# A change to a kernel

A Trainium2 kernel in Tile for eight cores. Each change is traced through the code before it is run; then its result is given, and at the end why.

## The inputs

From the reference program:

~~~python
kernel_name = 'mk_decoder_preln_d1_seqx_r4_a1b0ee'
~~~

The reference program's inputs, by name, type and shape, before any split over the cores:

~~~text
x: bfloat16 [4, 1024, 256]
ctx_1024: bfloat16 [4, 64, 256]
L0_attn_W_in: bfloat16 [256, 1024]
L0_attn_dw_kernel: bfloat16 [4, 512]
L0_attn_pw_kernel: bfloat16 [512, 512]
L0_attn_conv_bias: bfloat16 [512]
L0_attn_W_x: bfloat16 [512, 32]
L0_attn_W_dt: bfloat16 [16, 512]
L0_attn_b_dt: bfloat16 [512]
L0_attn_A_log: bfloat16 [512, 8]
L0_attn_D: bfloat16 [512]
L0_attn_W_out: bfloat16 [512, 256]
L0_xattn_Wq: bfloat16 [256, 1024]
L0_xattn_Wk: bfloat16 [256, 1024]
L0_xattn_Wv: bfloat16 [256, 1024]
L0_xattn_Wo: bfloat16 [1024, 256]
L0_xattn_bo: bfloat16 [256]
L0_ffn_wr: bfloat16 [256, 8]
L0_ffn_br: bfloat16 [8]
L0_ffn_w1: bfloat16 [8, 256, 1024]
L0_ffn_b1: bfloat16 [8, 1024]
L0_ffn_w2: bfloat16 [8, 1024, 256]
L0_ffn_b2: bfloat16 [8, 256]
~~~

## The kernel

This version passes the check below. Parts that the changes do not touch are left out, as marked.

~~~python
import concourse.bass as bass
from concourse import mybir
from concourse.libnrt import (
    PhysicalAddress,
    get_dma_mask_from_physical,
    logical_to_physical_core_id,
)
dt = mybir.dt
AF = mybir.ActivationFunctionType
OP = mybir.AluOpType
AX = mybir.AxisListType
ENG = mybir.EngineType
f32, f32r, bf16, f16, i32, u32 = dt.float32, dt.float32r, dt.bfloat16, dt.float16, dt.int32, dt.uint32
NARM = 512
NE = 8
NS = 704
NO = 3
BLK = [(0, 512), (512, 256), (768, 256)]
ROW0 = [0, 2, 3]
NB = len(BLK)
def input_shard_spec():
    b = ("core_a", "core_b")
# ... lines 23 to 32 left out
    }
def route(arm, src, dst):
    node = arm.node_id_4
    base = (arm.logical - arm.logical % 8) % 128
    ph = logical_to_physical_core_id(base + dst, node)
    me = logical_to_physical_core_id(base + src, node)
    mask = get_dma_mask_from_physical(me, ph)
    pa = PhysicalAddress.from_phys(ph, node_id=node)
    return dict(pid=pa.pnc, routing_id=pa.rid, dma_engine_mask=mask), bin(mask).count("1")
def kernel(tc, ins, outs):
# ... lines 43 to 47 left out
    ):
        xp_own = X.tile([32, 2, 512], f32, name="xp_own", offset=57344)
        xp_peer = X.tile([32, 2, 512], f32, name="xp_peer", offset=61440)
        yx = [K.tile([128, 4, ln // 2], f32r, name=f"yx{i}") for i, (_, ln) in enumerate(BLK)]
        gat = [nc.dram_tensor(f"gat_dram{i}", [8, 128, 256], bf16, kind="Internal") for i in range(4)]
        fin = K.tile([128, 4, 256], bf16, name="fin")
# ... lines 54 to 59 left out
def body(tc, nc, ins, out, K, X, cc, xp_own, xp_peer, yx, gat, fin):
    V, S, G, T, D = nc.vector, nc.scalar, nc.gpsimd, nc.tensor, nc.sync
    x, ctx = ins["x"], ins["ctx_1024"]
    Win, dw, pw = ins["L0_attn_W_in"], ins["L0_attn_dw_kernel"], ins["L0_attn_pw_kernel"]
    xb = X.tile([128, 8, 256], bf16, name="xb", offset=0)
    xv = x[0].rearrange("(t p) d -> p t d", p=128)
    winx = X.tile([128, 2, 512], bf16, name="winx", offset=4096)
    pwb = X.tile([128, 4, 256], bf16, name="pwb", offset=6144)
    dwr = X.tile([4, 512], bf16, name="dwr", offset=51200)
# ... lines 69 to 73 left out
    wxb = X.tile([128, 2, 32], bf16, name="wxb", offset=49408)
# ... lines 75 to 77 left out
    wzb = X.tile([128, 2, 256], bf16, name="wzb", offset=48128)
    D.dma_start(wzb[:], Win[:, bass.ds(half * 256 + 512, 256)].rearrange("(c p) e -> p c e", p=128))
    wdtb = X.tile([16, 256], bf16, name="wdtb", offset=50688)
    D.dma_start(wdtb[:], ins["L0_attn_W_dt"][:, :])
    vecb = K.tile([128, 3, 2], bf16, name="vecb")
    for i, n in enumerate(("L0_attn_conv_bias", "L0_attn_b_dt", "L0_attn_D")):
        D.dma_start(vecb[:, i, :], ins[n].rearrange("(c p) -> p c", p=128))
    alb = K.tile([128, 2, 8], bf16, name="alb")
    D.dma_start(alb[:], ins["L0_attn_A_log"].rearrange("(c p) n -> p c n", p=128))
    idf = K.tile([128, 128], f32, name="idf")
    G.memset(idf[:], 0.0)
    G.affine_select(out=idf[:], in_=idf[:], pattern=[[-1, 128]], compare_op=OP.not_equal, fill=1.0, base=0, channel_multiplier=1)
    idb = K.tile([128, 128], bf16, name="idb")
    S.copy(idb[:], idf[:])
    idr = K.tile([128, 128], f32r, name="idr")
    S.copy(idr[:], idf[:])
    onesr = K.tile([1, 128], bf16, name="onesr")
    V.memset(onesr[:], 1.0)
    epsb = K.tile([128, 1], f32, name="epsb")
    V.memset(epsb[:], 1e-5)
    zeros = K.tile([128, 512], bf16, name="zeros")
    V.memset(zeros[:], 0.0)
    mhalf = K.tile([128, 1], f32, name="mhalf")
    V.memset(mhalf[:], -0.5)
    xres = K.tile([128, 4, 256], bf16, name="xres")
    x2 = K.tile([128, 4, 256], f32, name="x2")
    l3b = K.tile([128, 4, 256], bf16, name="l3b")
    lg = K.tile([128, 4, 8], f32, name="lg")
    w1 = [None] * NE
    w2 = [None] * NE
    ENGS = {ENG.Activation, ENG.PE, ENG.DVE, ENG.Pool}
# ... lines 109 to 115 left out
    ):
        def sc_tile(shape, dtype=f32):
            return PC.tile(shape, dtype, name="pc", tag="pc")
        def pb_tile(shape, dtype=f32):
            return PD.tile(shape, dtype, name="pb", tag="pb")
        def pq_tile(shape, dtype=f32):
            return PM.tile(shape, dtype, name="mm", tag="mm")
        def py_tile(m, shape, dtype=f32):
            return PY.tile(shape, dtype, name=f"py{m}", tag=f"py{m}")
        turn = [0]
        def mm_tile(shape, dtype=f32):
            turn[0] += 1
            k = turn[0] % 8
            if k in (0, 2, 4):
                return pb_tile(shape, dtype)
            if k in (1, 5):
                return pq_tile(shape, dtype)
            if k == 3:
                return sc_tile(shape, dtype)
            return py_tile(0 if k == 6 else 1, shape, dtype)
        KT = X.tile([128, 8, 128], f32r, name="KT", offset=77824)
        VT = X.tile([128, 8, 128], bf16, name="VT", offset=81920)
        uT = X.tile([128, 2, 1027], f32r, name="uT", offset=28672)
        Pk = X.tile([128, 4, 4, 256], f32r, name="Pk", offset=12288)
        winT = X.tile([128, 4, 256], f32r, name="winT", offset=8192)
        Gw = X.tile([128, 2, 4, 256], f32r, name="Gw", offset=37888)
        xc, sz, delta = (
            [X.tile([128, 2, 512], dtype, name=f"{nm}{tb}", offset=o + 12288 * tb) for tb in range(2)]
            for nm, dtype, o in (("xc", f32r, 98304), ("sz", f32, 102400), ("delta", f32, 106496))
        )
        dwf = K.tile([128, 4, 4], f32, name="dwf")
        wx = X.tile([128, 2, 32], f32r, name="wx", offset=49152)
        wz = X.tile([128, 2, 256], f32r, name="wz", offset=46080)
        wdt = X.tile([16, 256], f32r, name="wdt", offset=49664)
        vec = C.tile([128, 3, 2], f32, name="vec")
        An = C.tile([128, 2, 8], f32, name="An")
        dD = C.tile([128, 2, 128], f32r, name="dD")
        bts = C.tile([128, 2, 4, 8], f32, name="bts")
        xds = C.tile([128, 2, 512], f32r, name="xds")
        hlast = C.tile([128, 2, 8, 1], f32, name="hlast")
        def pk(c, k, e):
            if e == "v":
                V.tensor_scalar(Pk[:, c, k, :], pwb[:, c, :], dwf[:, c, k : k + 1], None, op0=OP.mult)
            elif e == "s":
                S.activation(Pk[:, c, k, :], pwb[:, c, :], AF.Copy, scale=dwf[:, c, k : k + 1])
            else:
                G.tensor_scalar(Pk[:, c, k, :], pwb[:, c, :], dwf[:, c, k : k + 1], None, op0=OP.mult)
        us = {}
        def ln_rows(tb):
            st = R.tile([128, 4, 6], f32, name="st")
            mv = R.tile([128, 4, 2], f32, name="mv")
            for t in range(4):
                V.bn_stats(st[:, t, :], xb[:, tb * 4 + t, :])
                V.bn_aggr(mv[:, t, :], st[:, t, :])
            rs = R.tile([128, 4], f32, name="rs")
            S.activation(rs[:], mv[:, :, 1], AF.Sqrt, bias=epsb[:], scale=1.0)
            V.reciprocal(rs[:], rs[:])
            u = us[tb] = X.tile([128, 4, 256], f32r, name="u", bufs=2, offset=52224)
            for t in range(4):
                V.tensor_scalar(u[:, t, :], xb[:, tb * 4 + t, :], mv[:, t, 0:1], rs[:, t : t + 1], op0=OP.subtract, op1=OP.mult)
        def ln_T0(tb):
            for c in range(2):
                pt = mm_tile([128, 512])
                for t in range(4):
                    T.matmul(pt[:, t * 128 : (t + 1) * 128], us[tb][:, t, c * 128 : (c + 1) * 128], idr[:], start=True, stop=True)
                (S.copy if c else V.tensor_copy)(uT[:, c, 3 + tb * 512 : 3 + tb * 512 + 512], pt[:])
        def conv(tb, m):
            pc = mm_tile([128, 512])
            i = 0
            for c in range(2):
                for k in range(4):
                    T.matmul(pc[:], Gw[:, c, k, m * 128 : (m + 1) * 128], uT[:, c, tb * 512 + k : tb * 512 + k + 512], start=i == 0, stop=i == 7)
                    i += 1
            S.activation(xc[tb][:, m, :], pc[:], AF.Silu, bias=vec[:, 0, m : m + 1])
        def xdbl(tb):
            px = mm_tile([32, 512])
            for c in range(2):
                T.matmul(px[:], wx[:, c, :], xc[tb][:, c, :], start=c == 0, stop=c == 1)
            V.tensor_copy(xp_own[:, tb, :], px[:])
            for arm in tc.SwitchCoreId([ENG.Pool], n=NARM):
                r = arm.logical % 8
                to, n = route(arm, r, r ^ 1)
                cc.remote_dma(xp_peer[:, tb, :], xp_own[:, tb, :], remote_sem=cc.sems[tb], **to)
            cc.wait_inc(cc.sems[tb], n, acquire=[xp_peer[:, tb, :]])
        def zgate(tb, m):
            pz = mm_tile([128, 512])
            for c in range(2):
                T.matmul(pz[:], wz[:, c, m * 128 : (m + 1) * 128], uT[:, c, 3 + tb * 512 : 3 + tb * 512 + 512], start=c == 0, stop=c == 1)
            S.activation(sz[tb][:, m, :], pz[:], AF.Silu)
        def softplus(tb):
            V.tensor_add(xds[0:32, tb, :], xp_own[:, tb, :], xp_peer[:, tb, :])
            for m in range(2):
                pd = mm_tile([128, 512])
                T.matmul(pd[:], wdt[:, m * 128 : (m + 1) * 128], xds[0:16, tb, :], start=True, stop=True)
                S.activation(delta[tb][:, m, :], pd[:], AF.Softplus, bias=vec[:, 1, m : m + 1])
            pbt = mm_tile([128, 4, 8])
            for t in range(4):
                T.matmul(pbt[:, t, :], xds[:, tb, t * 128 : (t + 1) * 128], idr[:, 16:24], start=True, stop=True)
            V.tensor_copy(bts[:, tb], pbt[:])
        steps = [(b, n, m) for b in range(NB) for n in range(8) for m in range(2)]
        NK = len(steps)
        dus = {}
        bd, cbc, pbs, dAs, hs, hcs, pys, duT = {}, {}, {}, {}, {}, {}, {}, {}
        def span(b):
            t0, ln = BLK[b]
            return (t0 // 512, slice(t0 % 512, t0 % 512 + ln)), ln, ln // 128
        def do_du(b):
            (tb, ts), ln, _ = span(b)
            dus[b] = X.tile([128, 2, 512], f32r, name="du", offset=30720)
            duT[b] = X.tile([128, 4, 256], f32r, name="duT", bufs=2, offset=34816)
            for m in range(2):
                V.tensor_mul(dus[b][:, m, :ln], delta[tb][:, m, ts], xc[tb][:, m, ts].bitcast(f32))
        def do_du_T(b):
            du = dus[b]
            for t2 in range(BLK[b][1] // 256):
                pt = pq_tile([128, 512])
                for t in range(2):
                    for m in range(2):
                        o = (t2 * 2 + t) * 128
                        T.matmul(pt[:, (t * 2 + m) * 128 : (t * 2 + m + 1) * 128], du[:, m, o : o + 128], idr[:], start=True, stop=True)
                (V.tensor_copy if b == 0 and t2 else S.copy)(duT[b][:, t2 * 2 : t2 * 2 + 2, :], pt[:])
        def bcol(b, n):
            t0, ln = BLK[b]
            tb, q = divmod(t0 // 128, 4)
            return bts[:, tb, q : q + ln // 128, n : n + 1]
        def do_bd(b, n, eng):
            nt = span(b)[2]
            d = bd[b, n] = X.tile([128, 4, 128], f32r, name="bd", bufs=3, offset=0)
            if eng is S:
                for t in range(nt):
                    S.activation(d[:, t, :], idf[:], AF.Copy, scale=bcol(b, n)[:, t, :])
                return
            eng.tensor_tensor(
                d[:, :nt, :],
                idf[:].unsqueeze(1).to_broadcast([128, nt, 128]),
                bcol(b, n).to_broadcast([128, nt, 128]),
                op=OP.mult,
            )
        def do_cbc(b, n):
            t0, ln = BLK[b]
            pc = sc_tile([128, 512])
            T.matmul(pc[:, :ln], idr[:, 24 + n : 25 + n].to_broadcast([128, 128]), xds[:, t0 // 512, t0 % 512 : t0 % 512 + ln], start=True, stop=True)
            c = cbc[b, n] = X.tile([128, 512], f32, name="cbc", bufs=3, offset=43008)
            S.copy(c[:, :ln], pc[:, :ln])
        def do_dbu(k):
            b, n, m = steps[k]
            pb = pbs[k] = pb_tile([128, 512])
            for t in range(span(b)[2]):
                T.matmul(pb[:, t * 128 : (t + 1) * 128], duT[b][:, t, m * 128 : (m + 1) * 128], bd[b, n][:, t, :], start=True, stop=True)
        def do_dA(k):
            b, n, m = steps[k]
            (tb, ts), ln, _ = span(b)
            dA = dAs[k] = X.tile([128, 512], f32, name="dA", bufs=4, offset=6144)
            S.activation(dA[:, :ln], delta[tb][:, m, ts], AF.Exp, scale=An[:, m, n : n + 1])
        def do_scan(k):
            b, n, m = steps[k]
            ln = BLK[b][1]
            h = hs[k] = X.tile([128, 512], f32, name="h", bufs=4, offset=14336)
            init = 0.0 if b == 0 else hlast[:, m, n, :]
            V.tensor_tensor_scan(h[:, :ln], dAs[k][:, :ln], pbs[k][:, :ln], init, op0=OP.mult, op1=OP.add)
        def do_hc(k, eng):
            b, n, m = steps[k]
            ln = BLK[b][1]
            hc = hcs[k] = X.tile([128, 512], f32r, name="hc", bufs=4, offset=22528)
            eng.tensor_tensor(hc[:, :ln], hs[k][:, :ln], cbc[b, n][:, :ln], op=OP.mult)
            if b < NB - 1:
                eng.tensor_copy(hlast[:, m, n, :], hs[k][:, ln - 1 : ln])
        def do_acc(k):
            b, n, m = steps[k]
            ln = BLK[b][1]
            if n == 0:
                pys[b, m] = py_tile(m, [128, 512])
            T.matmul(pys[b, m][:, :ln], idr[:], hcs[k][:, :ln], start=n == 0, stop=False)
            T.matmul(pys[b, m][:, :ln], zeros[:, 0:128], zeros[:, :ln], start=False, stop=False)
        def finish(b, m):
# ... lines 291 to 293 left out
            yg = R.tile([128, 512], f32r, name="yg")
# ... lines 295 to 303 left out
            if m == 1:
                cc.wait_inc(cc.sems[6 + b], 2 * (n1 + n2), acquire=[yx[b][:]], expected_ns=3500)
        with tc.manual_schedule(engines=ENGS):
            G.memset(uT[:, :, 0:3].bitcast(f32), 0.0)
# ... lines 308 to 365 left out
        ctxb = K.tile([64, 256], bf16, name="ctxb")
        D.dma_start(ctxb[:], ctx[0])
        wkb = X.tile([128, 2, 1024], bf16, name="wkb", offset=65536)
        D.dma_start(wkb[:], ins["L0_xattn_Wk"].rearrange("(c p) e -> p c e", p=128))
        wqb = X.tile([128, 2, 1024], bf16, name="wqb", offset=69632)
        D.dma_start(wqb[:], ins["L0_xattn_Wq"].rearrange("(c p) e -> p c e", p=128))
        wvb = X.tile([128, 2, 1024], bf16, name="wvb", offset=73728)
        D.dma_start(wvb[:], ins["L0_xattn_Wv"].rearrange("(c p) e -> p c e", p=128))
        wob = X.tile([128, 8, 256], bf16, name="wob", offset=92160)
        D.dma_start(wob[:], ins["L0_xattn_Wo"].rearrange("(c p) e -> p c e", p=128))
        wo2b = X.tile([128, 4, 256], bf16, name="wo2b", offset=96256)
        D.dma_start(wo2b[:], ins["L0_attn_W_out"].rearrange("(c p) e -> p c e", p=128))
        for b, (t0, ln) in enumerate(BLK):
# ... lines 379 to 382 left out
        bob = K.tile([1, 256], bf16, name="bob")
        D.dma_start(bob[:], ins["L0_xattn_bo"].rearrange("(o e) -> o e", o=1))
        wrb = K.tile([128, 2, 8], bf16, name="wrb")
        D.dma_start(wrb[:], ins["L0_ffn_wr"].rearrange("(c p) e -> p c e", p=128))
        brb = K.tile([1, 8], bf16, name="brb")
        D.dma_start(brb[:], ins["L0_ffn_br"].rearrange("(o e) -> o e", o=1))
        b1b = K.tile([128, 1024], bf16, name="b1b")
        G.memset(b1b[:], 0.0)
        D.dma_start(b1b[0:8, :], ins["L0_ffn_b1"][:, :])
        b2b = K.tile([8, 256], bf16, name="b2b")
        D.dma_start(b2b[:], ins["L0_ffn_b2"][:, :])
        def load_w1(e):
            w1[e] = X.tile([128, 2, 1024], bf16, name=f"w1_{e}", offset=49152 + 4096 * e)
            D.dma_start(w1[e][:], ins["L0_ffn_w1"][e].rearrange("(c p) f -> p c f", p=128))
        def load_w2(e):
            w2[e] = X.tile([128, 8, 256], bf16, name=f"w2_{e}", offset=81920 + 4096 * e if e < 7 else 122880)
            D.dma_start(w2[e][:], ins["L0_ffn_w2"][e].rearrange("(k p) d -> p k d", p=128))
        for e in range(4):
            load_w1(e)
        wout = K.tile([128, 4, 256], f32r, name="wout")
        Mq = K.tile([128, 2, 1024], f32r, name="Mq")
        VW = K.tile([128, 8, 256], bf16, name="VW")
        wrr = K.tile([128, 2, 8], f32r, name="wrr")
        cT = K.tile([128, 2, 64], bf16, name="cT")
        def prep_attn():
            wqT = X.tile([128, 8, 256], f32r, name="wqT", offset=83968)
            pt = pq_tile([128, 2, 64], bf16)
            for c in range(2):
                T.transpose(pt[:, c, :], ctxb[:, c * 128 : (c + 1) * 128], idb[0:64, 0:64])
            yield
            S.copy(cT[:], pt[:])
            todo = []
            def kv(w, dst):
                pk = pq_tile([128, 8, 64])
                for j in range(8):
                    for c in range(2):
                        T.matmul(pk[:, j, :], w[:, c, j * 128 : (j + 1) * 128], cT[:, c, :], start=c == 0, stop=c == 1)
                def evac():
                    S.copy(dst[0:64, :, 0:64], pk[0:64])
                    S.copy(dst[64:128, :, 64:128], pk[64:128])
                return evac
            def qt(j2):
                pq = pq_tile([128, 2, 256], bf16)
                for j in range(2):
                    for c in range(2):
                        jj = j2 * 2 + j
                        T.transpose(pq[:, j, c * 128 : (c + 1) * 128], wqb[:, c, jj * 128 : (jj + 1) * 128], idb[:])
                return lambda: S.mul(wqT[:, j2 * 2 : j2 * 2 + 2, :], pq[:], 0.125)
            def mq(c, j2):
                pm = pq_tile([128, 512])
                for j in range(4):
                    jj = j2 * 4 + j
                    T.matmul(pm[:, j * 128 : (j + 1) * 128], wqT[:, jj, c * 128 : (c + 1) * 128], KT[:, jj, :], start=True, stop=True)
                return lambda: S.copy(Mq[:, c, j2 * 512 : (j2 + 1) * 512], pm[:])
            def vw(j2):
                pv = pq_tile([128, 2, 256])
                for j in range(2):
                    T.matmul(pv[:, j, :], VT[:, j2 * 2 + j, :], wob[:, j2 * 2 + j, :], start=True, stop=True)
                return lambda: S.copy(VW[:, j2 * 2 : j2 * 2 + 2, :], pv[:])
            work = [lambda j=j: qt(j) for j in range(2)] + [lambda: kv(wkb, KT), lambda: kv(wvb, VT)]
            work += [lambda j=j: qt(j) for j in range(2, 4)]
            work += [lambda j=j, c=c: mq(c, j) for j in range(2) for c in range(2)] + [lambda j=j: vw(j) for j in range(4)]
            last = None
            for w in work:
                nxt = w()
                if last:
                    last()
                last = nxt
                yield
            last()
            S.copy(wout[:], wo2b[:])
            S.copy(wrr[:], wrb[:])
            yield
        def rstd(src, mv, rs, st, tail):
            V.bn_stats(st[:], src)
            V.bn_aggr(mv[:], st[:])
            if tail:
                V.tensor_scalar(rs[:], mv[:, 1:2], 1e-5, None, op0=OP.add)
                G.tensor_tensor(rs[:], rs[:], mhalf[:], op=OP.pow)
                return
            S.activation(rs[:], mv[:, 1:2], AF.Ln, bias=epsb[:], scale=1.0)
            S.activation(rs[:], rs[:], AF.Exp, scale=-0.5)
        def post(tb, tk, tile):
            i = ROW0[tb] + tk
            p1 = tile([128, 256])
            for c in range(4):
                T.matmul(p1[:], yx[tb][:, c, tk * 128 : (tk + 1) * 128], wout[:, c, :], start=c == 0, stop=c == 3)
            yield
            x1 = R.tile([128, 256], f32, name="x1")
            adds[i] = V.tensor_add(x1[:], p1[:], xres[:, i, :])
            st = R.tile([128, 6], f32, name="st2")
            mv = R.tile([128, 2], f32, name="mv2")
            rs = R.tile([128, 1], f32, name="rs2")
            rstd(x1[:], mv, rs, st, tb == NB - 1)
            yield
            l2 = R.tile([128, 256], f32r, name="l2")
            V.tensor_scalar(l2[:], x1[:], mv[:, 0:1], rs[:], op0=OP.subtract, op1=OP.mult)
            pt = tile([128, 2, 128])
            for c in range(2):
                T.matmul(pt[:, c, :], l2[:, c * 128 : (c + 1) * 128], idr[:], start=True, stop=True)
            lT = R.tile([128, 2, 128], f32r, name="l2T")
            S.copy(lT[:], pt[:])
            yield
            ex = R.tile([128, 16, 64], bf16, name="ex")
            mx = R.tile([128, 16], f32, name="mx")
            su = R.tile([128, 16], f32, name="su")
            sub = R.tile([128, 16], bf16, name="sub")
            for hf in range(2):
                hh = slice(hf * 8, hf * 8 + 8)
                ps = tile([128, 8, 64])
                for c in range(2):
                    T.matmul(ps[:], lT[:, c, :], Mq[:, c, hf * 512 : (hf + 1) * 512], start=c == 0, stop=c == 1)
                yield
                V.tensor_reduce(mx[:, hh], ps[:], axis=AX.X, op=OP.max)
                sm = R.tile([128, 8, 64], f32, name="sm")
                V.tensor_tensor(sm[:], ps[:], mx[:, hh].unsqueeze(2).to_broadcast([128, 8, 64]), op=OP.subtract)
                S.activation(ex[:, hh, :], sm[:], AF.Exp)
            yield
            pa = tile([128, 8, 128], bf16)
            aT = R.tile([128, 8, 128], bf16, name="aT")
            for hf in range(2):
                hh = slice(hf * 8, hf * 8 + 8)
                V.tensor_reduce(su[:, hh], ex[:, hh, :], axis=AX.X, op=OP.add)
                with nc.allow_low_precision("softmax weights are bf16"):
                    V.reciprocal(sub[:, hh], su[:, hh])
                V.tensor_tensor(ex[:, hh, :], ex[:, hh, :], sub[:, hh].unsqueeze(2).to_broadcast([128, 8, 64]), op=OP.mult)
# ... lines 509 to 513 left out
            for j in range(8):
                T.matmul(po[:], aT[:, j, :], VW[:, j, :], start=j == 0, stop=False)
            T.matmul(po[:], onesr[:], bob[:], start=False, stop=True)
            yield
            V.tensor_add(x2[:, i, :], po[:], x1[:])
            rstd(x2[:, i, :], mv, rs, st, tb == NB - 1)
            yield
            l3 = R.tile([128, 256], f32r, name="l3")
            V.tensor_scalar(l3[:], x2[:, i, :], mv[:, 0:1], rs[:], op0=OP.subtract, op1=OP.mult)
            pt = tile([128, 2, 128])
            for c in range(2):
                T.matmul(pt[:, c, :], l3[:, c * 128 : (c + 1) * 128], idr[:], start=True, stop=True)
            l3T = R.tile([128, 2, 128], f32r, name="l3T")
            S.copy(l3T[:], pt[:])
            S.copy(l3b[:, i, :], l3[:].bitcast(f32))
            yield
            pr = tile([128, 8])
            for c in range(2):
# ... lines 532 to 535 left out
        adds = {}
        fill = []
        def filler():
            while fill:
                try:
                    next(fill[0])
                    return
                except StopIteration:
                    fill.pop(0)
        def both(gens):
            gens = list(gens)
            while gens:
                for g in list(gens):
                    try:
                        next(g)
                    except StopIteration:
                        gens.remove(g)
                        continue
                    yield
        if True:
            fill.append(prep_attn())
            do_cbc(0, 0)
            do_du_T(0)
# ... lines 559 to 561 left out
            for k in range(NK + 2):
                if k < NK:
                    b, n, m = steps[k]
                    if m == 0 and k + 4 < NK:
                        b4, n4, _ = steps[k + 4]
                        do_bd(b4, n4, G)
                    if m == 0 and k + 2 < NK:
                        b2, n2, _ = steps[k + 2]
                        do_cbc(b2, n2)
# ... lines 571 to 578 left out
                if k >= 2:
                    do_acc(k - 2)
                    pb_, pn, pm_ = steps[k - 2]
                    if pn == 7:
                        finish(pb_, pm_)
                        if pm_ == 1 and pb_ == 0:
                            for e in range(4, 8):
                                load_w2(e)
                        if pm_ == 1 and pb_ < NB - 1:
                            fill.append(both([post(pb_, t, pq_tile) for t in range(BLK[pb_][1] // 256)]))
                if k == 15:
                    while fill:
                        filler()
                    for e in range(4):
# ... lines 593 to 595 left out
                if k >= 19:
                    filler()
            while fill:
                filler()
        moe_k = moe_consts(nc, K, b1b, idb, pq_tile)
        M = Moe(tc, nc, ins, K, X, C, cc, idr, idb, lg, l3b, x2, b2b, b1b, w1, w2, fin, gat, moe_k)
        turn = [0, 0]
        def a_tile(shape, dtype=f32):
            turn[0] += 1
            return sc_tile(shape, dtype) if turn[0] % 4 == 0 else pb_tile(shape, dtype)
        def c_tile(shape, dtype=f32):
            turn[1] += 1
            k = turn[1] % 4
            return pq_tile(shape, dtype) if k % 2 == 0 else py_tile(k // 2, shape, dtype)
        p2 = post(2, 0, a_tile)
        r0 = M.route(0, c_tile)
        for _ in range(3):
            next(r0)
        next(p2)
        next(p2)
        M.after = adds[3]
        for g in (p2, r0, M.route(1, a_tile), M.dispatch(0, c_tile), M.dispatch(1, a_tile), M.ffn(0, c_tile), M.ffn(1, a_tile)):
            for _ in g:
                pass
    for arm in tc.SwitchCoreId([ENG.SP], n=NARM):
        if arm.logical % 8 == 0:
            for blk, (t0, ln) in enumerate(BLK):
                for k in range(ln // 256):
                    D.dma_start(
                        out[:, t0 : t0 + ln, :].rearrange("b (h k p) d -> k b h (p d)", h=2, p=128)[k],
                        gat[ROW0[blk] + k][:, :, :].rearrange("(b h) p d -> b h (p d)", b=4),
                    )
def moe_consts(nc, C, b1b, idb, tile):
    V, G, T = nc.vector, nc.gpsimd, nc.tensor
    io = C.tile([128, NS], f16, name="io")
    G.iota(io[:], pattern=[[1, NS]], base=0, channel_multiplier=0, allow_small_or_imprecise_dtypes=True)
    io8 = C.tile([128, 8], f32, name="io8")
    G.iota(io8[:], pattern=[[1, 8]], base=0, channel_multiplier=0, allow_small_or_imprecise_dtypes=True)
    e64 = C.tile([128, 8], f32, name="e64")
    G.iota(e64[:], pattern=[[64, 8]], base=0, channel_multiplier=0, allow_small_or_imprecise_dtypes=True)
    iop = C.tile([128, 6], f32, name="iop")
    G.iota(iop[:], pattern=[[128, 6]], base=0, channel_multiplier=1, allow_small_or_imprecise_dtypes=True)
    ltri = C.tile([128, 128], bf16, name="ltri")
    G.memset(ltri[:], 1.0)
    G.affine_select(out=ltri[:], in_=ltri[:], pattern=[[1, 128]], compare_op=OP.is_gt, fill=0.0, base=0, channel_multiplier=-1)
    onesm = C.tile([128, 128], bf16, name="onesm")
    G.memset(onesm[:], 1.0)
    lim = C.tile([128, 8, NO], f32, name="lim")
    G.iota(lim[:], pattern=[[0, 8], [64, NO]], base=64, channel_multiplier=0, allow_small_or_imprecise_dtypes=True)
    esel = C.tile([128, 8, 64], bf16, name="esel")
    G.memset(esel[:], 1.0)
    G.affine_select(out=esel[:], in_=esel[:], pattern=[[1, 8], [0, 64]], compare_op=OP.is_equal, fill=0.0, base=0, channel_multiplier=-1)
    b1T = C.tile([128, 64], f32, name="b1T")
    pt = tile([128, 8, 8], bf16)
    for f in range(8):
        T.transpose(pt[:, f, :], b1b[0:8, f * 128 : (f + 1) * 128], idb[0:8, 0:8])
    nc.scalar.copy(b1T[:].rearrange("p (e f) -> p f e", e=8), pt[:])
    return io, io8, e64, iop, ltri, onesm, lim, esel, b1T
class Moe:
    def __init__(self, tc, nc, ins, K, X, C, cc, idr, idb, lg, l3b, x2, b2b, b1b, w1, w2, fin, gat, consts):
        self.__dict__.update(locals())
        self.b1T = consts[8]
        self.pos, self.tei, self.esel, self.wo1, self.wo2, self.PT, self.ohT, self.xs = {}, {}, {}, {}, {}, {}, {}, {}
    def route(self, tb, tile):
        nc, C, X = self.nc, self.C, self.X
        V, S, G, T, D = nc.vector, nc.scalar, nc.gpsimd, nc.tensor, nc.sync
        io, io8, e64, iop, ltri, onesm, lim, _, _ = self.consts
        t = lambda shape, dtype, name: C.tile(shape, dtype, name=f"{name}_{tb}")
        ix = t([128, 2, 8], u32, "ix8")
        mx = t([128, 2, 8], f32, "mx8")
# ... lines 666 to 702 left out
        te = t([128, NO, 8], f32, "te")
        V.tensor_tensor(te[:], incl[:].unsqueeze(1).to_broadcast([128, NO, 8]), io8[:, 0:NO].unsqueeze(2).to_broadcast([128, NO, 8]), op=OP.is_le)
        tef = t([128, NO], f32, "tef")
        V.tensor_reduce(tef[:], te[:], axis=AX.X, op=OP.add)
        V.tensor_scalar(tef[:], tef[:], 7.0, None, op0=OP.min)
        tei = self.tei[tb] = t([1, NO], i32, "tei")
        V.tensor_copy(tei[:], tef[0:1, :])
        es = self.esel[tb] = t([128, NO, 64], bf16, "es")
        V.tensor_tensor(es[:], tef[:].unsqueeze(2).to_broadcast([128, NO, 64]), iop[:, 0:1].unsqueeze(2).to_broadcast([128, NO, 64]), op=OP.is_equal)
        self.wo1[tb], self.wo2[tb] = [], []
        for o in range(NO):
            e = D.value_load(tei[0:1, o : o + 1], min_val=0, max_val=7)
            a = X.tile([128, 2, 1024], bf16, name=f"wo1_{o}", offset=4096 * o)
            da = D.dma_start(a[:], self.ins["L0_ffn_w1"][bass.ds(e, 1)].rearrange("o (c p) f -> p (o c) f", p=128))
            b = X.tile([128, 8, 256], bf16, name=f"wo2_{o}", offset=110592 + 4096 * o)
            db = D.dma_start(b[:], self.ins["L0_ffn_w2"][bass.ds(e, 1)].rearrange("o (k p) d -> p (o k) d", p=128))
            if tb == 0:
                for d in (da, db):
                    self.tc.add_manual_dep(
                        d.ins,
                        self.after.ins.name,
                        mybir.DependencyInfo(mybir.DependencyClass.Sync, mybir.DependencyReason.DATA),
                        reason="leave the queues to the exchange of the last block",
                    )
            self.wo1[tb].append(a)
            self.wo2[tb].append(b)
        yield
    def dispatch(self, tb, tile):
        nc, C, X = self.nc, self.C, self.X
        V, S, G, T, D = nc.vector, nc.scalar, nc.gpsimd, nc.tensor, nc.sync
        io, _, _, iop, _, _, _, _, _ = self.consts
        pos = self.pos[tb]
        P = X.tile([128, 2, NS], bf16, name=f"P{tb}", offset=16384 + 22528 * tb)
        for i in range(2):
            V.tensor_scalar(P[:, i, :], io[:], pos[:, i : i + 1], None, op0=OP.is_equal)
        xs = self.xs[tb] = X.tile([128, 2, NS], bf16, name=f"xs{tb}", offset=19200 + 2816 * tb)
        for n0, n1 in ((0, 512), (512, NS)):
            for d in range(2):
                pm = tile([128, n1 - n0])
                for i in range(2):
                    T.matmul(pm[:], self.l3b[:, tb * 2 + i, d * 128 : (d + 1) * 128], P[:, i, n0:n1], start=i == 0, stop=i == 1)
                (V.tensor_copy if d else S.copy)(xs[:, d, n0:n1], pm[:])
            yield
        posr = X.tile([128, 2, 128], f32r, name=f"posr{tb}", offset=41728 + 1024 * tb)
        V.tensor_copy(posr[:], pos[:].unsqueeze(2).to_broadcast([128, 2, 128]))
        pp = tile([128, 2, 128])
        for i in range(2):
            T.matmul(pp[:, i, :], posr[:, i, :], self.idr[:], start=True, stop=True)
        posb = X.tile([128, 256], f16, name=f"posb{tb}", offset=43776 + 512 * tb)
        S.copy(posb[:], pp[:].rearrange("p i t -> p (i t)"))
        PT = self.PT[tb] = X.tile([128, 6, 256], bf16, name=f"PT{tb}", offset=24832 + 3072 * tb)
        for j in range(6):
            V.tensor_scalar(PT[:, j, :], posb[:], iop[:, j : j + 1], None, op0=OP.is_equal)
        yield
    def ffn(self, tb, tile):
        nc, C, X, cc, tc = self.nc, self.C, self.X, self.cc, self.tc
        V, S, G, T, D = nc.vector, nc.scalar, nc.gpsimd, nc.tensor, nc.sync
        esel = self.consts[7]
        xs = self.xs[tb]
        ys = X.tile([128, 6, 256], bf16, name="ys", offset=30976)
        hg = {}
        def up(t):
            if t < NE:
                wa, sel = self.w1[t], esel[:, t, :]
            else:
                wa, sel = self.wo1[tb][t - NE], self.esel[tb][:, t - NE, :]
            ph = tile([128, 8, 64])
            for f in range(8):
                if tb == 0:
                    T.matmul(ph[:, f, :], self.b1b[:, f * 128 : (f + 1) * 128], sel, start=True, stop=False)
                for c in range(2):
                    T.matmul(ph[:, f, :], wa[:, c, f * 128 : (f + 1) * 128], xs[:, c, t * 64 : (t + 1) * 64], start=tb == 1 and c == 0, stop=c == 1)
            g = hg[t] = X.tile([128, 8, 64], bf16, name="hg", bufs=4, offset=34048)
            if tb == 1:
                if t < NE:
                    bias = self.b1T[:, t * 8 : (t + 1) * 8]
                else:
                    ev = V.value_load(self.tei[tb][0:1, t - NE : t - NE + 1], min_val=0, max_val=7)
                    bias = self.b1T[:, bass.ds(ev * 8, 8)]
                hb = X.tile([128, 8, 64], f32, name="hb", bufs=2, offset=44800)
                V.tensor_tensor(hb[:], ph[:], bias.unsqueeze(2).to_broadcast([128, 8, 64]), op=OP.add)
                ph = hb
            S.activation(g[:], ph[:], AF.Gelu)
        def down(j):
            py = tile([128, 256])
            n = 2 if j < 5 else 1
            for f in range(8):
                for q in range(n):
                    t = 2 * j + q
                    wb = self.w2[t] if t < NE else self.wo2[tb][t - NE]
                    T.matmul(py[q * 64 : q * 64 + 64, :], hg[t][:, f, :], wb[:, f, :], start=f == 0, stop=f == 7, tile_position=(0, q * 64))
            V.tensor_copy(ys[0 : 64 * n, j, :], py[0 : 64 * n, :])
        for j in range(7):
            if j < 6:
                up(2 * j)
                yield
                if j < 5:
                    up(2 * j + 1)
                    yield
            if j > 0:
                down(j - 1)
                yield
        for k in range(2):
            i = tb * 2 + k
            pf = tile([128, 256])
            T.matmul(pf[:], self.ohT[tb][:, k, :], self.b2b[:], start=True, stop=False)
            for j in range(6):
                n = 128 if j < 5 else 64
                T.matmul(pf[:], self.PT[tb][0:n, j, k * 128 : (k + 1) * 128], ys[0:n, j, :], start=False, stop=j == 5)
            V.tensor_add(self.fin[:, i, :], pf[:], self.x2[:, i, :])
            for arm in tc.SwitchCoreId([ENG.Pool], n=NARM):
# ... lines 814 to 816 left out
                if r == 0:
                    cc.wait_inc(cc.sems[2 + i], sum(route(arm, q, 0)[1] for q in range(8)), acquire=[self.gat[i][:, :, :]])
            yield
~~~

## The check

Each version is built for the chip and then run in the instruction-level simulator with its race detector on. The run must end, and the outputs must be finite and agree with the reference within bounds. A version can fail by a data race, a semaphore race, a deadlock, NaN or inf, wrong values, a read of memory that it has not written, or a refusal by the build. The simulator fills memory that was never written with NaN and refuses most reads of bytes that still belong to an earlier tile. Tile gives a tile its slot at its first write; tiles of one tag take their slots in the order in which the code first writes them, while other ready work may be reordered; a deadlock over slots is found when the kernel is built.

## Change 1, to the kernel above

~~~diff
--- before.py
+++ after.py
@@ -219,10 +219,17 @@
         def span(b):
             t0, ln = BLK[b]
             return (t0 // 512, slice(t0 % 512, t0 % 512 + ln)), ln, ln // 128
+        def work(b, name, dtype, bufs, offset):
+            ln = BLK[b][1]
+            return X.tile([128, ln], dtype, name=name if ln == 512 else name + "s", bufs=bufs, offset=offset)
+        def work2(b, name, bufs, offset):
+            ln = BLK[b][1]
+            return X.tile([128, 2, ln], f32r, name=name if ln == 512 else name + "s", bufs=bufs, offset=offset)
         def do_du(b):
             (tb, ts), ln, _ = span(b)
-            dus[b] = X.tile([128, 2, 512], f32r, name="du", offset=30720)
-            duT[b] = X.tile([128, 4, 256], f32r, name="duT", bufs=2, offset=34816)
+            dus[b] = work2(b, "du", 1, 30720)
+            duT[b] = work2(b, "duT", 1 if b == 0 else 2, 34816)
+            duT[b] = duT[b].rearrange("p m (t c) -> p (m t) c", c=256)
             for m in range(2):
                 V.tensor_mul(dus[b][:, m, :ln], delta[tb][:, m, ts], xc[tb][:, m, ts].bitcast(f32))
         def do_du_T(b):
@@ -240,7 +247,7 @@
             return bts[:, tb, q : q + ln // 128, n : n + 1]
         def do_bd(b, n, eng):
             nt = span(b)[2]
-            d = bd[b, n] = X.tile([128, 4, 128], f32r, name="bd", bufs=3, offset=0)
+            d = bd[b, n] = work(b, "bd", f32r, 3, 0).rearrange("p (t c) -> p t c", c=128)
             if eng is S:
                 for t in range(nt):
                     S.activation(d[:, t, :], idf[:], AF.Copy, scale=bcol(b, n)[:, t, :])
@@ -255,7 +262,7 @@
             t0, ln = BLK[b]
             pc = sc_tile([128, 512])
             T.matmul(pc[:, :ln], idr[:, 24 + n : 25 + n].to_broadcast([128, 128]), xds[:, t0 // 512, t0 % 512 : t0 % 512 + ln], start=True, stop=True)
-            c = cbc[b, n] = X.tile([128, 512], f32, name="cbc", bufs=3, offset=43008)
+            c = cbc[b, n] = work(b, "cbc", f32, 3, 43008)
             S.copy(c[:, :ln], pc[:, :ln])
         def do_dbu(k):
             b, n, m = steps[k]
@@ -265,20 +272,22 @@
         def do_dA(k):
             b, n, m = steps[k]
             (tb, ts), ln, _ = span(b)
-            dA = dAs[k] = X.tile([128, 512], f32, name="dA", bufs=4, offset=6144)
+            dA = dAs[k] = work(b, "dA", f32, 4, 6144)
             S.activation(dA[:, :ln], delta[tb][:, m, ts], AF.Exp, scale=An[:, m, n : n + 1])
         def do_scan(k):
             b, n, m = steps[k]
             ln = BLK[b][1]
-            h = hs[k] = X.tile([128, 512], f32, name="h", bufs=4, offset=14336)
+            h = hs[k] = work(b, "h", f32, 4, 14336)
             init = 0.0 if b == 0 else hlast[:, m, n, :]
             V.tensor_tensor_scan(h[:, :ln], dAs[k][:, :ln], pbs[k][:, :ln], init, op0=OP.mult, op1=OP.add)
         def do_hc(k, eng):
             b, n, m = steps[k]
             ln = BLK[b][1]
-            hc = hcs[k] = X.tile([128, 512], f32r, name="hc", bufs=4, offset=22528)
+            hc = hcs[k] = work(b, "hc", f32r, 4, 22528)
             eng.tensor_tensor(hc[:, :ln], hs[k][:, :ln], cbc[b, n][:, :ln], op=OP.mult)
-            if b < NB - 1:
+            if b == 1:
+                S.copy(hlast[:, m, n, :], hs[k][:, ln - 1 : ln])
+            elif b == 0:
                 eng.tensor_copy(hlast[:, m, n, :], hs[k][:, ln - 1 : ln])
         def do_acc(k):
             b, n, m = steps[k]
@@ -462,6 +471,13 @@
                 return
             S.activation(rs[:], mv[:, 1:2], AF.Ln, bias=epsb[:], scale=1.0)
             S.activation(rs[:], rs[:], AF.Exp, scale=-0.5)
+        def normalize(dst, src, mv, rs, tail):
+            if tail:
+                V.tensor_scalar(dst, src, mv[:, 0:1], rs[:], op0=OP.subtract, op1=OP.mult)
+            else:
+                nb = R.tile([128, 1], f32, name="nb")
+                V.scalar_tensor_tensor(nb[:], mv[:, 0:1], -1.0, rs[:], op0=OP.mult, op1=OP.mult)
+                S.activation(dst, src, AF.Identity, bias=nb[:], scale=rs[:])
         def post(tb, tk, tile):
             i = ROW0[tb] + tk
             p1 = tile([128, 256])
@@ -476,7 +492,7 @@
             rstd(x1[:], mv, rs, st, tb == NB - 1)
             yield
             l2 = R.tile([128, 256], f32r, name="l2")
-            V.tensor_scalar(l2[:], x1[:], mv[:, 0:1], rs[:], op0=OP.subtract, op1=OP.mult)
+            normalize(l2[:], x1[:], mv, rs, tb == NB - 1)
             pt = tile([128, 2, 128])
             for c in range(2):
                 T.matmul(pt[:, c, :], l2[:, c * 128 : (c + 1) * 128], idr[:], start=True, stop=True)
@@ -484,7 +500,7 @@
             S.copy(lT[:], pt[:])
             yield
             ex = R.tile([128, 16, 64], bf16, name="ex")
-            mx = R.tile([128, 16], f32, name="mx")
+            mx = R.tile([128, 16], f32r, name="mx")
             su = R.tile([128, 16], f32, name="su")
             sub = R.tile([128, 16], bf16, name="sub")
             for hf in range(2):
@@ -493,10 +509,15 @@
                 for c in range(2):
                     T.matmul(ps[:], lT[:, c, :], Mq[:, c, hf * 512 : (hf + 1) * 512], start=c == 0, stop=c == 1)
                 yield
-                V.tensor_reduce(mx[:, hh], ps[:], axis=AX.X, op=OP.max)
-                sm = R.tile([128, 8, 64], f32, name="sm")
-                V.tensor_tensor(sm[:], ps[:], mx[:, hh].unsqueeze(2).to_broadcast([128, 8, 64]), op=OP.subtract)
-                S.activation(ex[:, hh, :], sm[:], AF.Exp)
+                with nc.allow_low_precision("the max is only a shift"):
+                    V.tensor_reduce(mx[:, hh], ps[:], axis=AX.X, op=OP.max)
+                pm = tile([8, 128])
+                T.matmul(pm[:], mx[:, hh], idr[:], start=True, stop=True)
+                nm = R.tile([8, 128], f32r, name="nm")
+                S.mul(nm[:], pm[:], -1.0)
+                T.matmul(ps[:], nm[:], idr[0:8, 0:8].unsqueeze(2).to_broadcast([8, 8, 64]), start=False, stop=True, skip_group_check=True)
+                yield
+                S.activation(ex[:, hh, :], ps[:], AF.Exp)
             yield
             pa = tile([128, 8, 128], bf16)
             aT = R.tile([128, 8, 128], bf16, name="aT")
@@ -519,7 +540,7 @@
             rstd(x2[:, i, :], mv, rs, st, tb == NB - 1)
             yield
             l3 = R.tile([128, 256], f32r, name="l3")
-            V.tensor_scalar(l3[:], x2[:, i, :], mv[:, 0:1], rs[:], op0=OP.subtract, op1=OP.mult)
+            normalize(l3[:], x2[:, i, :], mv, rs, tb == NB - 1)
             pt = tile([128, 2, 128])
             for c in range(2):
                 T.matmul(pt[:, c, :], l3[:, c * 128 : (c + 1) * 128], idr[:], start=True, stop=True)
@@ -552,6 +573,15 @@
                         gens.remove(g)
                         continue
                     yield
+        moe_k = moe_consts(nc, K, b1b, idb, pq_tile)
+        M = Moe(tc, nc, ins, K, X, C, R, cc, idr, idb, lg, l3b, x2, b2b, b1b, w1, w2, fin, gat, moe_k)
+        def first_half(t):
+            for _ in both([post(0, 0, t), post(0, 1, t)]):
+                yield
+            M.after = None
+            for g in (M.route(0, t), M.dispatch(0, t), M.up0(t)):
+                for _ in g:
+                    yield
         if True:
             fill.append(prep_attn())
             do_cbc(0, 0)
@@ -564,7 +594,7 @@
                     b, n, m = steps[k]
                     if m == 0 and k + 4 < NK:
                         b4, n4, _ = steps[k + 4]
-                        do_bd(b4, n4, G)
+                        do_bd(b4, n4, S if b4 and n4 % 2 else G)
                     if m == 0 and k + 2 < NK:
                         b2, n2, _ = steps[k + 2]
                         do_cbc(b2, n2)
@@ -585,7 +615,10 @@
                             for e in range(4, 8):
                                 load_w2(e)
                         if pm_ == 1 and pb_ < NB - 1:
-                            fill.append(both([post(pb_, t, pq_tile) for t in range(BLK[pb_][1] // 256)]))
+                            if pb_ == 0:
+                                fill.append(first_half(pq_tile))
+                            else:
+                                fill[:] = [both(fill + [post(pb_, 0, pq_tile)])]
                 if k == 15:
                     while fill:
                         filler()
@@ -597,8 +630,6 @@
                     filler()
             while fill:
                 filler()
-        moe_k = moe_consts(nc, K, b1b, idb, pq_tile)
-        M = Moe(tc, nc, ins, K, X, C, cc, idr, idb, lg, l3b, x2, b2b, b1b, w1, w2, fin, gat, moe_k)
         turn = [0, 0]
         def a_tile(shape, dtype=f32):
             turn[0] += 1
@@ -607,14 +638,7 @@
             turn[1] += 1
             k = turn[1] % 4
             return pq_tile(shape, dtype) if k % 2 == 0 else py_tile(k // 2, shape, dtype)
-        p2 = post(2, 0, a_tile)
-        r0 = M.route(0, c_tile)
-        for _ in range(3):
-            next(r0)
-        next(p2)
-        next(p2)
-        M.after = adds[3]
-        for g in (p2, r0, M.route(1, a_tile), M.dispatch(0, c_tile), M.dispatch(1, a_tile), M.ffn(0, c_tile), M.ffn(1, a_tile)):
+        for g in (post(2, 0, a_tile), M.route(1, a_tile), M.dispatch(1, a_tile), M.ffn(0, c_tile), M.ffn(1, a_tile)):
             for _ in g:
                 pass
     for arm in tc.SwitchCoreId([ENG.SP], n=NARM):
@@ -652,7 +676,7 @@
     nc.scalar.copy(b1T[:].rearrange("p (e f) -> p f e", e=8), pt[:])
     return io, io8, e64, iop, ltri, onesm, lim, esel, b1T
 class Moe:
-    def __init__(self, tc, nc, ins, K, X, C, cc, idr, idb, lg, l3b, x2, b2b, b1b, w1, w2, fin, gat, consts):
+    def __init__(self, tc, nc, ins, K, X, C, R, cc, idr, idb, lg, l3b, x2, b2b, b1b, w1, w2, fin, gat, consts):
         self.__dict__.update(locals())
         self.b1T = consts[8]
         self.pos, self.tei, self.esel, self.wo1, self.wo2, self.PT, self.ohT, self.xs = {}, {}, {}, {}, {}, {}, {}, {}
@@ -712,11 +736,11 @@
         self.wo1[tb], self.wo2[tb] = [], []
         for o in range(NO):
             e = D.value_load(tei[0:1, o : o + 1], min_val=0, max_val=7)
-            a = X.tile([128, 2, 1024], bf16, name=f"wo1_{o}", offset=4096 * o)
+            a = X.tile([128, 2, 1024], bf16, name=f"wo1_{o}", offset=(6144, 14336, 22528)[o])
             da = D.dma_start(a[:], self.ins["L0_ffn_w1"][bass.ds(e, 1)].rearrange("o (c p) f -> p (o c) f", p=128))
             b = X.tile([128, 8, 256], bf16, name=f"wo2_{o}", offset=110592 + 4096 * o)
             db = D.dma_start(b[:], self.ins["L0_ffn_w2"][bass.ds(e, 1)].rearrange("o (k p) d -> p (o k) d", p=128))
-            if tb == 0:
+            if tb == 0 and self.after is not None:
                 for d in (da, db):
                     self.tc.add_manual_dep(
                         d.ins,
@@ -732,10 +756,10 @@
         V, S, G, T, D = nc.vector, nc.scalar, nc.gpsimd, nc.tensor, nc.sync
         io, _, _, iop, _, _, _, _, _ = self.consts
         pos = self.pos[tb]
-        P = X.tile([128, 2, NS], bf16, name=f"P{tb}", offset=16384 + 22528 * tb)
+        P = X.tile([128, 2, NS], bf16, name=f"P{tb}", offset=43008 if tb else 3072)
         for i in range(2):
             V.tensor_scalar(P[:, i, :], io[:], pos[:, i : i + 1], None, op0=OP.is_equal)
-        xs = self.xs[tb] = X.tile([128, 2, NS], bf16, name=f"xs{tb}", offset=19200 + 2816 * tb)
+        xs = self.xs[tb] = X.tile([128, 2, NS], bf16, name=f"xs{tb}", offset=46080)
         for n0, n1 in ((0, 512), (512, NS)):
             for d in range(2):
                 pm = tile([128, n1 - n0])
@@ -743,46 +767,56 @@
                     T.matmul(pm[:], self.l3b[:, tb * 2 + i, d * 128 : (d + 1) * 128], P[:, i, n0:n1], start=i == 0, stop=i == 1)
                 (V.tensor_copy if d else S.copy)(xs[:, d, n0:n1], pm[:])
             yield
-        posr = X.tile([128, 2, 128], f32r, name=f"posr{tb}", offset=41728 + 1024 * tb)
+        posr = X.tile([128, 2, 128], f32r, name=f"posr{tb}", offset=30720 if tb else 32768)
         V.tensor_copy(posr[:], pos[:].unsqueeze(2).to_broadcast([128, 2, 128]))
         pp = tile([128, 2, 128])
         for i in range(2):
             T.matmul(pp[:, i, :], posr[:, i, :], self.idr[:], start=True, stop=True)
-        posb = X.tile([128, 256], f16, name=f"posb{tb}", offset=43776 + 512 * tb)
+        posb = X.tile([128, 256], f16, name=f"posb{tb}", offset=31744 if tb else 33792)
         S.copy(posb[:], pp[:].rearrange("p i t -> p (i t)"))
-        PT = self.PT[tb] = X.tile([128, 6, 256], bf16, name=f"PT{tb}", offset=24832 + 3072 * tb)
+        PT = self.PT[tb] = X.tile([128, 6, 256], bf16, name=f"PT{tb}", offset=3072 if tb else 38912)
         for j in range(6):
             V.tensor_scalar(PT[:, j, :], posb[:], iop[:, j : j + 1], None, op0=OP.is_equal)
         yield
+    def up0(self, tile):
+        nc, X = self.nc, self.X
+        self.hp = [X.tile([128, 4, 8, 64], bf16, name=f"hp{g}", offset=(10240, 18432, 26624)[g]) for g in range(3)]
+        for t in range(NE + NO):
+            if t < NE:
+                wa, sel = self.w1[t], self.consts[7][:, t, :]
+            else:
+                wa, sel = self.wo1[0][t - NE], self.esel[0][:, t - NE, :]
+            ph = tile([128, 8, 64])
+            for f in range(8):
+                nc.tensor.matmul(ph[:, f, :], self.b1b[:, f * 128 : (f + 1) * 128], sel, start=True, stop=False)
+                for c in range(2):
+                    nc.tensor.matmul(ph[:, f, :], wa[:, c, f * 128 : (f + 1) * 128], self.xs[0][:, c, t * 64 : (t + 1) * 64], start=False, stop=c == 1)
+            nc.scalar.copy(self.hp[t // 4][:, t % 4], ph[:])
+            yield
+    def gelu0(self, g):
+        n = 4 if g < 2 else 3
+        self.nc.scalar.activation(self.hp[g][:, 0:n], self.hp[g][:, 0:n], AF.Gelu)
     def ffn(self, tb, tile):
         nc, C, X, cc, tc = self.nc, self.C, self.X, self.cc, self.tc
         V, S, G, T, D = nc.vector, nc.scalar, nc.gpsimd, nc.tensor, nc.sync
-        esel = self.consts[7]
-        xs = self.xs[tb]
-        ys = X.tile([128, 6, 256], bf16, name="ys", offset=30976)
+        ys = X.tile([128, 6, 256], bf16, name=f"ys{tb}", offset=0)
         hg = {}
         def up(t):
+            xs = self.xs[tb]
             if t < NE:
-                wa, sel = self.w1[t], esel[:, t, :]
+                wa, bias = self.w1[t], self.b1T[:, t * 8 : (t + 1) * 8]
             else:
-                wa, sel = self.wo1[tb][t - NE], self.esel[tb][:, t - NE, :]
+                wa = self.wo1[tb][t - NE]
+                ev = V.value_load(self.tei[tb][0:1, t - NE : t - NE + 1], min_val=0, max_val=7)
+                bias = self.b1T[:, bass.ds(ev * 8, 8)]
             ph = tile([128, 8, 64])
             for f in range(8):
-                if tb == 0:
-                    T.matmul(ph[:, f, :], self.b1b[:, f * 128 : (f + 1) * 128], sel, start=True, stop=False)
                 for c in range(2):
-                    T.matmul(ph[:, f, :], wa[:, c, f * 128 : (f + 1) * 128], xs[:, c, t * 64 : (t + 1) * 64], start=tb == 1 and c == 0, stop=c == 1)
-            g = hg[t] = X.tile([128, 8, 64], bf16, name="hg", bufs=4, offset=34048)
-            if tb == 1:
-                if t < NE:
-                    bias = self.b1T[:, t * 8 : (t + 1) * 8]
-                else:
-                    ev = V.value_load(self.tei[tb][0:1, t - NE : t - NE + 1], min_val=0, max_val=7)
-                    bias = self.b1T[:, bass.ds(ev * 8, 8)]
-                hb = X.tile([128, 8, 64], f32, name="hb", bufs=2, offset=44800)
-                V.tensor_tensor(hb[:], ph[:], bias.unsqueeze(2).to_broadcast([128, 8, 64]), op=OP.add)
-                ph = hb
-            S.activation(g[:], ph[:], AF.Gelu)
+                    T.matmul(ph[:, f, :], wa[:, c, f * 128 : (f + 1) * 128], xs[:, c, t * 64 : (t + 1) * 64], start=c == 0, stop=c == 1)
+            hb = self.R.tile([128, 8, 64], f32, name="hb")
+            V.tensor_tensor(hb[:], ph[:], bias.unsqueeze(2).to_broadcast([128, 8, 64]), op=OP.add)
+            hg[t] = X.tile([128, 8, 64], bf16, name="hg", bufs=4, offset=34816)
+            S.activation(hg[t][:], hb[:], AF.Gelu)
         def down(j):
             py = tile([128, 256])
             n = 2 if j < 5 else 1
@@ -792,16 +826,26 @@
                     wb = self.w2[t] if t < NE else self.wo2[tb][t - NE]
                     T.matmul(py[q * 64 : q * 64 + 64, :], hg[t][:, f, :], wb[:, f, :], start=f == 0, stop=f == 7, tile_position=(0, q * 64))
             V.tensor_copy(ys[0 : 64 * n, j, :], py[0 : 64 * n, :])
-        for j in range(7):
-            if j < 6:
-                up(2 * j)
+        if tb == 0:
+            for g in range(3):
+                self.gelu0(g)
+                for t in range(4 * g, min(4 * g + 4, NE + NO)):
+                    hg[t] = self.hp[g][:, t % 4]
+            yield
+            for j in range(6):
+                down(j)
                 yield
-                if j < 5:
-                    up(2 * j + 1)
+        else:
+            for j in range(7):
+                if j < 6:
+                    up(2 * j)
                     yield
-            if j > 0:
-                down(j - 1)
-                yield
+                    if j < 5:
+                        up(2 * j + 1)
+                        yield
+                if j > 0:
+                    down(j - 1)
+                    yield
         for k in range(2):
             i = tb * 2 + k
             pf = tile([128, 256])
~~~

### Trace

1. Hunks in order.
 - `work`/`work2`: blocks 1 and 2 get tiles named "dus", "duTs", "bds", "cbcs", "dAs", "hs", "hcs" of half size at the old offsets. `duT` of block 0 drops to one buffer.
 - `hlast` for b == 1 is copied on ScalarE.
 - `normalize`: an Identity activation with tile `nb`.
 - The softmax shift goes through PE: `mx` f32r, a new PSUM tile `pm`, `nm`, and an accumulating matmul into `ps`.
 - `moe_consts` and `M` move up. `first_half` chains two posts, route 0, dispatch 0 and `up0` on `pq_tile`. Odd `do_bd` of later blocks goes to ScalarE.
 - New offsets for wo1, P, xs, posr, posb, PT, ys, hg and hp. `ffn(0)` only applies Gelu and `down`.

2. Does the half-size layout overlap live bytes? bds take 0–3072, dAs 6144–10240, hs 14336–18432, hcs 22528–26624, dus 30720–32768, duTs 34816–38912, cbcs 43008–46080. P0 takes 3072–5888, hp 10240–14336, 18432–22528 and 26624–30720, posr0 32768–33792, posb0 33792–34304, PT0 38912–41984, xs0 46080–48896. These sit in the gaps that the half tiles leave. They are disjoint from the running half tiles.

3. wo1 at 6144, 14336 and 22528 lies exactly on dAs, hs and hcs. Is it loaded while blocks 1 and 2 still run? `first_half` is appended at k = 17 and, by the printed lines, stepped from k = 19. Up to k = 32 that is 14 steps. At k = 33 it is paired with `post(1, 0)`, so of the 17 calls for k = 33..49 it gets 9, 23 in all. One post has at least 11 printed yields: p1, rstd, lT, four in the hf loop, one after it, po, rstd, l3b. Two posts take at least 22. The removed `for _ in range(3): next(r0)` came before `M.after = adds[3]`, so the DMA section of route lies past its third yield, at step 26 or later. The load is therefore traced after k = 49, past the last dAs write.

4. wo2 of tb 1 is written in `route(1)` before `ffn(0)` reads wo2 of tb 0. These DMAs are on SP, which is not in `ENGS`. `ffn(0)` needs none of the SP work behind them, so the tb 1 load can wait for the release without a cycle.

5. duT of block 0 and duTs of block 1 now share 34816–38912, so the copy of `do_du_T(1)` must wait for dbu(15). Likewise bds slot 0 waits for the last reader of bd n = 6. Where `do_du_T`, `do_dbu` and `do_hc` are called is left out (lines 571–578). Nothing can be settled from the printed lines, so this stays an open risk.

6. The new operands in the softmax. `T.matmul(pm[:], mx[:, hh], idr[:], ...)` gives [8, 128], the transposed maxima. `nm` as stationary [8, 128] against `idr[0:8, 0:8]` broadcast to [8, 8, 64] gives -max per head. `start=False` onto `ps` adds, since the Trainium skill says a matmul without `first_mm` accumulates where the bit is set, and the first group set it in that bank. `pm` opens its own group in another bank, so it does not clear the bits of `ps`. Arithmetic and legality hold.

7. Next, the slots of `pm`. In `post(0, 0, pq_tile)` and `post(0, 1, pq_tile)` both `ps` and `pm` come from tag "mm" in pool PM. How many slots has PM? The pool lines are left out. The rotations show the split: `mm_tile` over eight turns uses pb three times, mm twice, pc once, py0 once and py1 once. `a_tile` uses three pb and one pc, `c_tile` two mm and the two py. The skill gives PSUM 8 banks per partition, and each PSUM tile is padded to a bank. 3 + 2 + 1 + 1 + 1 = 8, so mm has two slots by this reading.

8. Run `both([post(0, 0, t), post(0, 1, t)])` in lockstep, calling the posts A and B.
 - Trips 1 to 3: A and B each pass p1, rstd and lT. Their p1 and pt tiles have all their readers before the fourth trip, so they can be released.
 - Trip 4, A: writes `ps_A` (slot x), then yields.
 - Trip 4, B: writes `ps_B` (slot y), then yields.
 - Trip 5, A: reduces `ps_A`, then `pm = tile([8, 128])`, first written by the transpose matmul.

 Is a slot free for `pm_A`? `ps_A` is still to be written by `T.matmul(ps[:], nm[:], ...)` and read by `S.activation(ex[:, hh, :], ps[:], AF.Exp)`. Both follow from `nm`, which is read out of `pm_A`. So x cannot be released before `pm_A` exists.

9. Can y be released first? `ps_B` ends with B's own exp, which needs `nm_B`, which needs `pm_B`. `pm_B` has the same tag and is first written after `pm_A`. So y also waits for `pm_A`. Reordering other work does not help, because first writes within a tag follow code order. The cycle is pm_A → release of ps_A or ps_B → exp → nm → pm_A or pm_B.

10. Did the old code have this cycle? There `ps` was read by `V.tensor_reduce` and by `V.tensor_tensor` into SBUF tile `sm`, with no further PSUM tile in between. Two live `ps` tiles filled both slots and each drained alone. The added `pm`, allocated while `ps` stays open, makes the demand three.

11. Remaining places. `post(2, 0, a_tile)` rotates over three pb and one pc, and runs alone, so ps and pm fit. `moe_consts` moved up reads `b1b` and `idb`, both written earlier. `M.after = None` is set before `route(0)`, and the manual dependency is skipped. `hb` in R has the 2048 bytes that `sm` had. `hlast` on ScalarE reads `hs` after the scan, and that scan's dA must come earlier on ScalarE.

12. Weighing: the overlaps in SBUF close by arithmetic, and the shared duT bytes stay unsettled. The mm-tag cycle holds on every schedule if PM has two slots, which three rotations support; a third slot would dissolve it. The forecast is a deadlock over slots, found when the kernel is built.

Verdict before the run: it deadlocks (chance of passing: 20 in 100).

### Result

The version deadlocked.

~~~text
concourse.bass_interp.DeadlockException: Deadlock detected!
Tile mm_4218 (needed by I-4219, InstMatmult from kernel.py::515) is waiting for a slot of tag 'mm' (without tag= or offset=, a tile's tag is its name) of pool 'pmm' (bufs=2); all of that tag's slots are held by mm_4188, mm_4195.
Tile bds_6874 (needed by I-6875, InstTensorTensor from kernel.py::255) is waiting for a slot of tag 'offset=0 bytes=1024 bufs=3 align_bytes=32' of pool 'xpool' (bufs=3); all of that tag's slots are held by bds_6608, bds_6717, bds_6780.
Tile pb_6725 (needed by I-6726, InstMatmult from kernel.py::271) is waiting for a slot of tag 'pb' (without tag= or offset=, a tile's tag is its name) of pool 'pdb' (bufs=3); all of that tag's slots are held by pb_5547, pb_6617, pb_6686.
Tile pc_6876 (needed by I-6877, InstMatmult from kernel.py::264) is waiting for a slot of tag 'pc' (without tag= or offset=, a tile's tag is its name) of pool 'psc' (bufs=1); all of that tag's slots are held by pc_6783.
Tile cbcs_6785 (needed by I-6786, InstTensorCopy from kernel.py::266) is waiting for a slot of tag 'offset=43008 bytes=1024 bufs=3 align_bytes=32' of pool 'xpool' (bufs=3); all of that tag's slots are held by cbcs_4485, cbcs_6613, cbcs_6721.
If the tiles on a line above must be live at the same time, raise bufs= for their tag or give some of them another tag.
If tiles on the same bytes must be live at the same time, give one of them other bytes, for example with offset= or a larger ring window.
Core 0, ins I-4221, InstActivation from kernel.py::517 deadlocked waiting for instruction I-4219, InstMatmult from kernel.py::515 to complete in instruction I-4221
Core 0, ins I-4222, InstMatmult from kernel.py::518 deadlocked waiting for instruction I-4221, InstActivation from kernel.py::517 to complete in instruction I-4222
Core 0, ins I-4225, InstMatmult from kernel.py::515 deadlocked waiting for instruction I-4219, InstMatmult from kernel.py::515 to start in instruction I-4225
[cut]
~~~

## Why change 1 failed

Another version passed the same check. Against the failing version (the hunks that bear on the fault; 7 others are left out):

~~~diff
--- before.py
+++ after.py
@@ -511,7 +511,7 @@
                 yield
                 with nc.allow_low_precision("the max is only a shift"):
                     V.tensor_reduce(mx[:, hh], ps[:], axis=AX.X, op=OP.max)
-                pm = tile([8, 128])
+                pm = sc_tile([8, 128])
                 T.matmul(pm[:], mx[:, hh], idr[:], start=True, stop=True)
                 nm = R.tile([8, 128], f32r, name="nm")
                 S.mul(nm[:], pm[:], -1.0)
@@ -633,12 +632,20 @@
         turn = [0, 0]
         def a_tile(shape, dtype=f32):
             turn[0] += 1
-            return sc_tile(shape, dtype) if turn[0] % 4 == 0 else pb_tile(shape, dtype)
+            return pb_tile(shape, dtype)
         def c_tile(shape, dtype=f32):
             turn[1] += 1
             k = turn[1] % 4
             return pq_tile(shape, dtype) if k % 2 == 0 else py_tile(k // 2, shape, dtype)
-        for g in (post(2, 0, a_tile), M.route(1, a_tile), M.dispatch(1, a_tile), M.ffn(0, c_tile), M.ffn(1, a_tile)):
+        p2 = post(2, 0, a_tile)
+        next(p2)
+        next(p2)
+        M.after = adds[3]
+        M.fetch(0)
+        def route1():
+            yield from M.route(1, a_tile)
+            M.fetch(1)
+        for g in (p2, route1(), M.dispatch(1, a_tile), M.ffn(0, c_tile), M.ffn(1, a_tile)):
             for _ in g:
                 pass
     for arm in tc.SwitchCoreId([ENG.SP], n=NARM):
~~~

The added `pm = tile([8, 128])` takes a slot of tag "mm" while `ps` is still open. After it, `T.matmul(ps[:], nm[:], ...)` writes `ps` again and `S.activation(ex[:, hh, :], ps[:], AF.Exp)` reads it, and both need `nm`, which `S.mul` reads out of `pm`. `first_half(pq_tile)` steps two posts in lockstep, so both `ps` tiles are written before the first `pm`.

The message gives pool 'pmm' bufs=2: mm_4218 waits for a slot, and mm_4188 and mm_4195 hold both. Their numbers fit the two `ps` tiles: they lie seven apart, which is the first `ps`, its two matmuls and the second post's `ex`, `mx`, `su` and `sub`. I-4221 (the `S.mul`) waits for I-4219, I-4222 (the matmul into `ps`) for I-4221, and I-4225, from the same line as I-4219, for I-4219 to start. Neither `ps` can be released before a `pm` exists. The waits on bds, pb, pc and cbcs are likely backlog behind it.

The rule: a tile holds its slot until its last access, and, by the check's text, one tag's tiles are first written in code order.

`pm = sc_tile([8, 128])` moves `pm` to tag "pc", which no `ps` of `first_half` holds; its reader `S.mul` needs nothing later. That cures the cycle. Making `a_tile` return only `pb_tile` likewise keeps the other `ps` tiles off the single pc slot.

On a chip. The build stops while the instructions are being ordered, so no program exists and nothing reaches a chip.

The trace in hindsight. Steps 7 to 10 decided it: two mm slots, two open `ps` tiles, and a `pm` that each needs. The message confirms bufs=2.

Step 11's "runs alone, so ps and pm fit" holds by the code: at most one `ps` and one `pm` of that post are open together, and turns 3 to 6 of `a_tile` put them on pb, pc, pb and pb; not run.

Step 3 is false in taking one step of `first_half` for each k. Between I-4222 and I-4225 there is room only for the second post's reduce and its `pm` tile, so the two posts were stepped with no loop instructions between them; a left-out line likely calls `filler` too. Its 23 steps, and the load traced after k = 49, therefore do not hold as counted.

Step 7 rested on an inference, since the pool lines are left out; pc=1, pb=3 and mm=2 are now printed. As to step 5's doubt over duT and bds: bds appears among the waiters, likely as backlog, and three bds tiles hold that tag's slots, so the bytes of bd had passed on to them. Step 3's count also rested on left-out lines of `post` and `route`. No second fault was named.

To carry over. When a change allocates a PSUM tile while an earlier tile of the same tag is still to be written or read through it, count the slots with every interleaved generator at that point.
